# A change to a kernel

A Trainium2 kernel in Tile. Each change is traced through the code before it is run; then its result is given, and at the end why.

## The inputs

From the reference program:

~~~python
kernel_name = 'mk_pixart_seq_d2_seqx_r4_bf32a9'
~~~

The reference program's inputs, by name, type and shape:

~~~text
x: float32 [8, 512, 256]
cond_1024: float32 [8, 256]
ctx_768: float32 [8, 64, 192]
L0_xcond_adaln_w: float32 [2304, 256]
L0_xcond_adaln_b: float32 [2304]
L0_xcond_qn_w: float32 [16]
L0_xcond_qn_b: float32 [16]
L0_xcond_kn_w: float32 [16]
L0_xcond_kn_b: float32 [16]
L0_xcond_ca_in_w: float32 [768, 256]
L0_xcond_ca_in_b: float32 [768]
L0_xcond_ca_out_w: float32 [256, 256]
L0_xcond_ca_out_b: float32 [256]
L0_xcond_cond_w: float32 [256, 192]
L0_xcond_cond_b: float32 [256]
L0_xcond_w1: float32 [1024, 256]
L0_xcond_w3: float32 [1024, 256]
L0_xcond_w2: float32 [256, 1024]
L1_xcond_ln1_w: float32 [256]
L1_xcond_ln1_b: float32 [256]
L1_xcond_g1_w: float32 [256, 256]
L1_xcond_g1_b: float32 [256]
L1_xcond_b1_w: float32 [256, 256]
L1_xcond_b1_b: float32 [256]
L1_xcond_ln2_w: float32 [256]
L1_xcond_ln2_b: float32 [256]
L1_xcond_g2_w: float32 [256, 256]
L1_xcond_g2_b: float32 [256]
L1_xcond_b2_w: float32 [256, 256]
L1_xcond_b2_b: float32 [256]
L1_xcond_sa_wq: float32 [256, 1024]
L1_xcond_sa_wkv: float32 [256, 2048]
L1_xcond_sa_wo: float32 [1024, 256]
L1_xcond_sa_bo: float32 [256]
L1_xcond_ca_lnc_w: float32 [192]
L1_xcond_ca_lnc_b: float32 [192]
L1_xcond_ca_wq: float32 [256, 1024]
L1_xcond_ca_wkv: float32 [192, 2048]
L1_xcond_ca_wo: float32 [1024, 256]
L1_xcond_ca_bo: float32 [256]
L1_xcond_ff_w1: float32 [256, 1024]
L1_xcond_ff_b1: float32 [1024]
L1_xcond_ff_w2: float32 [1024, 256]
L1_xcond_ff_b2: float32 [256]
~~~

## The kernel

This version passes the check below. Parts that the changes do not touch are left out, as marked.

~~~python
from contextlib import ExitStack
import numpy as np
import concourse.bass as bass
import concourse.tile as tile
from concourse import mybir
from concourse.masks import make_identity
from concourse._compat import with_exitstack
F32 = mybir.dt.float32
I32 = mybir.dt.int32
AF = mybir.ActivationFunctionType
ALU = mybir.AluOpType
AX = mybir.AxisListType
ENG = mybir.EngineType
B, N, D, H, T, CD, FF = 8, 512, 256, 16, 64, 192, 1024
P = 128
NT = N // P
EPS0, EPS1 = 1e-6, 1e-5
HD0, HD1 = D // H, 64
DX = D + HD0
NPAIR = H // 2
_COLS = {}
_n = 0
for _name, _w in (("qw", 1), ("qb", 1), ("kw", 1), ("kb", 1), ("bq", 2), ("bk", 2), ("condb", 2),
                  ("ln1w", 2), ("ln1b", 2), ("ln2w", 2), ("ln2b", 2), ("lncw", 2), ("lncb", 2),
                  ("ffb1", 8), ("mask", 8), ("parity", 2)):
    _COLS[_name] = (_n, _n + _w)
    _n += _w
NCOL = _n
_ROWS = {n: (i * D, (i + 1) * D) for i, n in enumerate(("bv", "cab0", "sabo", "cabo", "ffb2"))}
SH_SA, SC_SA, G_SA, SH_CA, SC_CA, G_CA, SH_FF, SC_FF, G_FF = (i * D for i in range(9))
BOUND = 1e18
class Block:
    def __init__(self, scores, values):
        self.scores, self.values = scores, values
        self.before, self.after = [], []
def run_blocks(blocks, beside=None):
    beside = dict(beside or {})
    for fn in beside.pop(-1, []):
        fn()
    early, late = {}, {}
    for i, bl in enumerate(blocks):
        for lead, fn in bl.before:
            early.setdefault(max(i - lead, 0), []).append(fn)
        for lag, fn in bl.after:
            late.setdefault(i + 1 + lag, []).append(fn)
    i = 0
    while i <= len(blocks) or any(k >= i for k in (*late, *beside)):
        for fn in early.get(i, []):
            fn()
        if i < len(blocks):
            for fn in blocks[i].scores:
                fn()
        if 1 <= i <= len(blocks):
            for fn in blocks[i - 1].values:
                fn()
        for fn in (*late.get(i, []), *beside.get(i, [])):
            fn()
        i += 1
def fast_path(ctx: ExitStack, tc: tile.TileContext, a: dict, out: bass.AP):
    nc = tc.nc
    const = ctx.enter_context(tc.tile_pool(name="const", bufs=1))
    xpool = ctx.enter_context(tc.tile_pool(name="xpool", bufs=1))
    small = ctx.enter_context(tc.tile_pool(name="small", bufs=4))
    dram = ctx.enter_context(tc.tile_pool(name="dram", bufs=2, space=bass.MemoryType.DRAM))
    psum = ctx.enter_context(tc.tile_pool(name="psum", bufs=2, space=bass.MemoryType.PSUM))
# ... lines 66 to 71 left out
        return psum.tile([P, 512], F32, tag="D", name="ps_D", bufs=1)
    def bank_x():
        turns[0] += 1
        n = turns[0] % (2 + len(extra))
        if n < len(extra):
            return extra[n]()
        return psum.tile([P, 512], F32, tag="X", name="ps_X", bufs=2)
    extra.append(bank_d)
    def mm(o, lhsT, rhs, start=True, stop=True):
        nc.tensor.matmul(o, lhsT, rhs, start=start, stop=stop)
    ident = const.tile([P, P], F32, name="ident")
    make_identity(nc, ident)
    ones = const.tile([1, P], F32, name="ones")
    nc.gpsimd.memset(ones, 1.0)
    mhalf = const.tile([P, 64], F32, name="mhalf")
    nc.gpsimd.memset(mhalf, -0.5)
    cols = const.tile([P, NCOL], F32, name="cols")
# ... lines 89 to 91 left out
    chk = const.tile([P, 2, 128], F32, name="chk")
    nc.vector.memset(chk, 1.0)
# ... lines 94 to 97 left out
    def col(name):
        lo, hi = _COLS[name]
        return cols[:, lo:hi]
    def row(name):
        lo, hi = _ROWS[name]
        return rows[:, lo:hi]
    checks = [0]
    def check(src):
        c = checks[0]
        checks[0] += 1
        for i, op in enumerate((ALU.max, ALU.min)):
            nc.vector.tensor_reduce(chk[:, i, c : c + 1], src, AX.X, op)
    xs = [xpool.tile([P, NT, D], F32, name=f"x{b}") for b in range(B)]
    def load_x(b):
        nc.sync.dma_start(xs[b], a["x"][b].rearrange("(t p) d -> p t d", p=P))
    def load_w(name, place, p=P):
        w = wpool.tile([P, 2048], F32, tag=f"w{place}", name=f"w_{name}", bufs=1)
        k = a[name].shape[0] // p
# ... lines 116 to 127 left out
    def rstd_of(var, n, eps):
        r = small.tile([P, 64], F32, tag="rstd", name="rstd")
        nc.vector.tensor_scalar_add(r[:, :n], var, eps)
        nc.gpsimd.tensor_tensor(r[:, :n], r[:, :n], mhalf[:, :n], ALU.pow)
        return r
    def layernorm(dst, src, eps, parts=NT, width=D):
        st = small.tile([P, NT, 6], F32, tag="st", name="st")
        mv = small.tile([P, NT, 2], F32, tag="mv", name="mv")
        for t in range(parts):
            nc.vector.bn_stats(st[:, t, :], src[:, t, :])
            nc.vector.bn_aggr(mv[:, t, :], st[:, t, :])
        r = rstd_of(mv[:, :parts, 1], parts, eps)
        for t in range(parts):
            nc.vector.tensor_scalar(dst[:, t, :width], src[:, t, :], mv[:, t, 0:1], r[:, t : t + 1],
                                    ALU.subtract, ALU.mult)
    l0 = ctx.enter_context(ExitStack())
    keep0 = l0.enter_context(tc.tile_pool(name="keep0", bufs=1))
    modT = keep0.tile([P, 8, B], F32, name="modT")
    w_q0 = keep0.tile([P, 2, D], F32, name="w_q0")
    w_o0 = keep0.tile([P, 2, D], F32, name="w_o0")
    kb0 = keep0.tile([P, 2, B, 2, T], F32, name="kb0")
    vb0 = keep0.tile([P, B, NPAIR, 2, HD0], F32, name="vb0")
    qk_cols = keep0.tile([P, 2], F32, name="qk_cols")
    modd = dram.tile([B, 9 * D], F32, name="modd")
    sa0 = l0.enter_context(ExitStack())
    wk = sa0.enter_context(tc.tile_pool(name="sa0", bufs=2, side="right"))
    hs = [wk.tile([P, NT, H, 32], F32, name=f"h{i}", bufs=1) for i in range(2)]
# ... lines 155 to 245 stand in the diff
            mm(ps[:, :D], kvT[:, kc, t * P : (t + 1) * P], wv0[:, kc, :], kc == 0, kc == 1)
        pv = ps[:, :D].rearrange("p (h e d) -> p h e d", e=2, d=HD0)
        bv = row("bv").rearrange("p (h e d) -> p h e d", e=2, d=HD0)
        for i in range(2):
            r = slice(T * i, T * i + T)
# ... lines 251 to 261 stand in the diff
                                        ALU.add, ALU.mult)
                nc.vector.tensor_scalar(bm[:, k, :], gbT[:, lo + k, :], 1.0, col(wb)[:, k : k + 1],
                                        ALU.add, ALU.mult)
                nc.vector.tensor_tensor(bm[:, k, :], bm[:, k, :], gbT[:, lo + 2 + k, :], ALU.add)
    ctx_z = sp.tile([P, 4, CD], F32, name="ctx_z")
    def context1():
        for k in range(2):
            ps = bank_x()
            for t in range(4):
                nc.tensor.transpose(ps[:96, t * P : (t + 1) * P], ctx_z[:, t, k * 96 : (k + 1) * 96], ident)
            nc.vector.tensor_scalar(ctxzT[:, k, :], ps[:96, :], col("lncw")[:96, k : k + 1],
                                    col("lncb")[:96, k : k + 1], ALU.mult, ALU.add)
    def spread(dst, b, lo, n):
        nc.sync.dma_start(dst, modd[b : b + 1, lo : lo + n].to_broadcast([P, n]))
    def transposed(pool, z, b, am, bm, bufs=2):
        hT = pool.tile([P, 2, N], F32, tag="hT", name="hT", bufs=bufs)
        for k in range(2):
            ps = bank_x()
            for t in range(NT):
                nc.tensor.transpose(ps[:, t * P : (t + 1) * P], z[:, t, k * P : (k + 1) * P], ident)
            nc.scalar.activation(hT[:, k, :], ps, AF.Identity, bias=bm[:, k, b : b + 1], scale=am[:, k, b : b + 1])
        return hT
    def normed(pool, b, eps):
        z = pool.tile([P, NT, D], F32, tag="z", name="z", bufs=1)
        layernorm(z, xs[b], eps)
        return z
    def add_row(b, r):
        nc.gpsimd.tensor_tensor(xs[b], xs[b], r[:, None, :].to_broadcast([P, NT, D]), ALU.add)
# ... lines 290 to 293 left out
        ps = bank_x()
# ... lines 295 to 297 left out
    def add_to(b):
        def take(qp, ps):
            x = xs[b][:, 2 * qp : 2 * qp + 2, :]
            nc.vector.tensor_tensor(x, ps, x, ALU.add)
        return take
    def add_gated(pool, b, gate):
        def take(qp, ps):
            tmp = pool.tile([P, 2, D], F32, tag="tmp", name="tmp", bufs=1)
            nc.vector.tensor_tensor(tmp, ps, gate[:, None, :].to_broadcast([P, 2, D]), ALU.mult)
            x = xs[b][:, 2 * qp : 2 * qp + 2, :]
            nc.vector.tensor_tensor(x, x, tmp, ALU.add)
        return take
    def flat(d):
        v = d.rearrange({2: "h n -> (h n)", 3: "j e n -> (j e n)"}[len(d.shape)])
        return v.rearrange("(p i) -> p i", p=P)
    blocks = []
    beside = {}
    def at(i, fn):
        beside.setdefault(max(i, -1), []).append(fn)
    CYCLE = H + 2
    X0, X1 = 9, 13
# ... lines 319 to 367 stand in the diff
            lo = c * P + par * HD0
            for t in range(NT):
                nc.tensor.transpose(ps[:, t * P : (t + 1) * P], s["z"][:, t, lo : lo + P], ident)
            q = wk.tile([P, N], F32, tag="q", name="q", bufs=2)
            k = wk.tile([P, N], F32, tag="k", name="k", bufs=2)
            nc.scalar.activation(q, ps, AF.Identity, bias=qk_cols[:, 1:2], scale=qk_cols[:, 0:1])
            nc.vector.tensor_scalar(k, ps, col("kw"), col("kb"), ALU.mult, ALU.add)
            s[g] = (q, k)
        def block(g, kt):
            c, par = divmod(g, 2)
            pr = {}
            def score():
                q, k = s[g]
                pss = [bank_s() for _ in range(2)]
                for j in range(4):
                    r = slice(32 * j, 32 * j + HD0)
                    mm(pss[j // 2][:, j % 2, :], k[r, kt * P : (kt + 1) * P], q[r, :])
                for u in range(2):
                    pr[u] = wk.tile([P, 2, N], F32, tag="p", name="p", bufs=4)
                    nc.scalar.activation(pr[u], pss[u], AF.Exp, scale=HD0 ** -0.5)
            def value():
                if kt == 0:
                    s["o", g] = bank_o()
                for j in range(4):
                    mm(s["o", g][32 * j : 32 * j + 32, :], s["h"][:, kt, 8 * c + 2 * j + par, :], pr[j // 2][:, j % 2, :],
# ... lines 393 to 398 left out
        def group_back(g):
            c, par = divmod(g, 2)
# ... lines 401 to 403 left out
            for t in range(NT):
                nc.tensor.transpose(ps[:, t * P : (t + 1) * P], s["oT", g][:, t * P : (t + 1) * P], ident)
            o = s["attn"][:, :, c * P : (c + 1) * P].rearrange("p t (j e d) -> p t j e d", j=4, e=2)[:, :, :, par, :]
            i = ps.rearrange("p (t j e) -> p t j e", t=NT, j=4)
            inv = small.tile([P, NT, 4], F32, tag="inv", name="inv")
            den = small.tile([P, NT, 4], F32, tag="den", name="den")
            nc.vector.tensor_copy(den, i[:, :, :, HD0])
            nc.vector.reciprocal(inv, den)
            nc.vector.tensor_tensor(o, i[:, :, :, 0:HD0], inv[:, :, :, None].to_broadcast([P, NT, 4, HD0]), ALU.mult)
            check(inv.rearrange("p t j -> p (t j)"))
            if g == 3:
                at_, x = s["attn"], xs[b]
                gate = s["bc"][:, None, 2 * D : 3 * D].to_broadcast([P, NT, D])
                nc.gpsimd.tensor_tensor(at_, at_, gate, ALU.mult)
                nc.gpsimd.tensor_tensor(x, x, at_, ALU.add)
        n = 0
        for g in range(4):
            for kt in range(NT):
                while n in (X0, X1):
                    n += 1
                i = base + n
# ... lines 425 to 441 stand in the diff
                            at(i - 4, lambda c=c: head_scale(c))
                if kt == 0:
                    at(i - 2, lambda g=g: queries_keys(g))
                if kt == NT - 1:
                    at(i + 1, lambda g=g: group_end(g))
                    at(i + 2, lambda g=g: group_back(g))
                n += 1
    def batch2(b):
        s = {}
        base = CYCLE * (b + 1)
        def prepare():
            s["gate"] = gate = wk2.tile([P, D], F32, tag="gate", name="gate", bufs=3)
            spread(gate, b, G_CA, D)
            s["z"] = normed(wk2, b, EPS0)
            gb = wk2.tile([P, D], F32, tag="gb", name="gb", bufs=1)
            nc.gpsimd.tensor_tensor(gb, gate, row("cab0"), ALU.mult)
            add_row(b, gb)
        def turn():
            s["hT"] = transposed(wk2, s["z"], b, modT[:, 2:4, :], modT[:, 0:2, :])
        def queries(c):
# ... lines 462 to 465 left out
            nc.vector.tensor_scalar_add(q, ps, col("bq")[:, c : c + 1])
        def block(c):
            def score():
                pss = [bank_s() for _ in range(2)]
                for j in range(4):
                    r = slice(32 * j, 32 * j + 32)
                    mm(pss[j // 2][:, j % 2, :], kb0[r, c, b, :, :].rearrange("p e t -> p (e t)"), s[c][r, :])
                for u in range(2):
                    s["p", c, u] = p = wk.tile([P, 2, N], F32, tag="p", name="p", bufs=4)
                    nc.scalar.activation(p, pss[u], AF.Exp, scale=HD0 ** -0.5)
            def value():
                o = bank_x()
                for j in range(4):
                    mm(o[32 * j : 32 * j + 32, :], vb0[:, b, 4 * c + j, :, :].rearrange("p e d -> p (e d)"),
# ... lines 480 to 493 left out
        def inverse(c):
# ... lines 495 to 500 left out
            nc.sync.dma_start(rb, rd.rearrange("j e n -> (j e) n")[:, None, :].to_broadcast([8, HD0, N]))
# ... lines 502 to 507 left out
        for c, n in enumerate((X0, X1)):
            blocks[base + n] = block(c)
            at(base + n + 3, lambda c=c: inverse(c))
            at(base + n + 5, lambda c=c: scaled(c))
        for qp in range(2):
            at(base + CYCLE + 1 + qp, lambda qp=qp: project_out(qp, lambda k: s["oT", k], w_o0, 2,
                                                            add_gated(wk2, b, s["gate"])))
    def batch3(b):
        s = {}
        base = CYCLE * (b + 2) + (3 if b in (B - 3, B - 2) else 0)
        def prepare():
            s["gate"] = gate = wk3.tile([P, D], F32, tag="gate3", name="gate3")
            spread(gate, b, G_FF, D)
            s["z"] = normed(wk2, b, EPS0)
        def turn():
            s["hT"] = transposed(wk2, s["z"], b, modT[:, 6:8, :], modT[:, 4:6, :])
        def up(f):
            if f == 0:
                s["hid"] = wk3.tile([P, 8, N], F32, tag="hid", name="hid", bufs=1)
            fs = slice(f * P, (f + 1) * P)
# ... lines 528 to 534 left out
            nc.scalar.activation(t, pss[0], AF.Tanh, scale=0.5)
            nc.vector.scalar_tensor_tensor(t, t, 1.0, pss[0], ALU.add, ALU.mult)
            nc.vector.tensor_tensor(s["hid"][:, f, :], pss[1], t, ALU.mult)
        def down(t):
            qp, j = divmod(t, 2)
            if j == 0:
                s["ps"] = bank_x()
            project_tile(s["ps"], j, lambda k: s["hid"][:, k, :], w_2, 8, t)
            if j == 1:
                add_gated(wk2, b, s["gate"])(qp, s["ps"].rearrange("p (j d) -> p j d", j=2))
        at(base + 5, prepare)
        at(base + 7, turn)
        for f in range(8):
            at(base + 8 + f, lambda f=f: up(f))
        for t in range(4):
            at(base + 16 + t, lambda t=t: down(t))
    blocks = [Block([], []) for _ in range(CYCLE * (B + 2))]
# ... lines 552 to 565 stand in the diff
        t1 = wk.tile([P, N], F32, tag="t1", name="t1")
        t2 = wk.tile([P, N], F32, tag="t2", name="t2")
        t1, t2 = (t[:, :].rearrange("p (j n) -> p j n", n=shape[-1]) for t in (t1, t2))
        nc.vector.tensor_tensor(t1, ps, c.to_broadcast(shape), ALU.mult)
        for i in range(2):
            src, d = slice(64 * i, 64 * i + 64), slice(64 - 64 * i, 128 - 64 * i)
            nc.vector.tensor_tensor(t2[d], ps[src], sn[src].to_broadcast([64, *shape[1:]]), ALU.mult)
        nc.gpsimd.tensor_tensor(dst, t1, t2, ALU.add)
    kv1_stack = ExitStack()
    kv1 = {}
    def open_keys1():
        kv1["pool"] = pool = kv1_stack.enter_context(tc.tile_pool(name="kv1", bufs=2))
        kv1["w"] = w = pool.tile([96, 2, H * HD1], F32, name="w_ck", bufs=1)
        load_k(w, a["ca_wk2"], 96)
        for n in ("rope_c", "rope_s2"):
            kv1[n] = t = pool.tile([P, T], F32, name=f"t_{n}", bufs=1)
            nc.sync.dma_start(t, a[n][:, 0:T])
    def keys1(p):
# ... lines 584 to 593 stand in the diff
        nonlocal wk2
        sp_stack.close()
        wk2 = l0.enter_context(tc.tile_pool(name="ca0", bufs=2))
        open_keys1()
    def open_ff():
        nonlocal wk3, w_1, w_3, w_2
        kv1_stack.close()
        wk3 = l0.enter_context(tc.tile_pool(name="ff0", bufs=2))
        w_1, w_3, w_2 = (wk3.tile([P, k, n // k], F32, tag=name, name=name, bufs=1)
                         for name, k, n in (("w_1", 2, 2048), ("w_3", 2, 2048), ("w_2", 8, 2048)))
        for w, name in ((w_1, "w1T"), (w_3, "w3T"), (w_2, "w2T")):
            load_k(w, a[name])
    def open_block1():
        nonlocal wpool, nk, rope_c, rope_s, w_sq, w_sk, w_sv, w_so
        sa0.close()
        wpool = ctx.enter_context(tc.tile_pool(name="wpool", bufs=5, side="right"))
        nk = ctx.enter_context(tc.tile_pool(name="nk", bufs=1, side="right"))
        rope_c, rope_s = load_table("rope_c", "c"), load_table("rope_s4", "s")
        w_sq = load_w("sa_wq4", 0)
        w_sk = load_w("sa_wk4", 1)
        w_sv = load_w("sa_wv", 2)
        w_so = load_w("sa_wo", 3)
    def first_norm():
        nonlocal ready
        ready = normed(nk, 0, EPS1)
        add_row(0, row("sabo"))
    def first_turn():
        nonlocal ready
        ready = transposed(nk, ready, 0, a1, b1, 1)
# ... lines 623 to 637 stand in the diff
    kvs = []
    def kv_first():
        w = wpool.tile([P, 2, NPAIR, 2, T], F32, tag="w4", name="kv", bufs=1)
        kvs.append((w[:, 0], w[:, 1]))
        return kvs[0]
    def load_kb(b):
        for i in range(4):
            r = slice(32 * i, 32 * i + 32)
            nc.sync.dma_start(kvs[b % 2][0][r, :, i % 2, :], k_d[r, :, b, :])
    def load_vb(b):
        for e in range(2):
            r = slice(64 * e, 64 * e + 64)
# ... lines 650 to 654 left out
        ps = bank_x()
# ... lines 656 to 660 left out
    with tc.tile_pool(name="ph4", bufs=2) as wk:
        NG = H // 4
# ... lines 663 to 665 left out
        def last(slot, fn):
            steps.setdefault(slot, []).append(fn)
        def batch4(b):
            s = {}
            base = 2 * NG * b
            def rows_():
                s["z"] = normed(nk, b, EPS1)
# ... lines 673 to 675 left out
            def values(half, ts):
                if ts[0] == 0:
                    s["v", half] = wk.tile([P, NT, 512], F32, tag="v", name="v")
                for t in ts:
                    ps = bank_x()
                    for k in range(2):
                        mm(ps, s["hT"][:, k, t * P : (t + 1) * P], w_sv[:, k, half * 512 : (half + 1) * 512],
                           k == 0, k == 1)
                    nc.scalar.copy(s["v", half][:, t, :], ps)
            def turned(g, w, tag, pss=None):
                even, odd = pss or (bank_x(), bank_x())
                for e, ps in enumerate((even, odd)):
# ... lines 688 to 694 left out
                nc.gpsimd.tensor_tensor(r[0], ec, os, ALU.subtract)
# ... lines 696 to 700 left out
            def score(g, kt):
                pss = [bank_s() for _ in range(2)]
                for e in range(2):
                    for j in range(4):
                        r = slice(32 * j, 32 * j + 32)
                        mm(pss[j // 2][:, j % 2, :], s["k", g][e][r, kt * P : (kt + 1) * P], s["q", g][e][r, :],
                           e == 0, e == 1)
                for u in range(2):
                    s["p", g, kt, u] = pr = wk.tile([P, 2, N], F32, tag="p", name="p", bufs=6)
                    nc.scalar.activation(pr, pss[u], AF.Exp, scale=HD1 ** -0.5)
# ... lines 711 to 754 left out
            def inverse_back(g):
                d = s["inv", g]
                for u in range(2):
                    s["rb", g, u] = rb = wk.tile([P, N], F32, tag="rb", name="rb", bufs=3)
                    for e in range(2):
                        queue(g).dma_start(rb[64 * e : 64 * e + 64, :],
                                           d[2 * u + e : 2 * u + e + 1, :].to_broadcast([64, N]))
            def scaled(g, engines=None):
                for u, eng in enumerate(engines or [nc.gpsimd] * 2):
                    o = s["oT", 2 * g + u]
                    eng.tensor_tensor(o, o, s["rb", g, u], ALU.mult)
            def out_tiles(qp):
                project_out(qp, lambda k: s["oT", k], w_so, 8, add_to(b))
            if b:
                last(base - 5, rows_)
                last(base - 3, turn)
                last(base - 3, lambda: queries(0))
                last(base - 2, lambda: values(0, (0, 1)))
                last(base - 2, lambda: keys(0))
# ... lines 774 to 832 left out
        with tc.manual_schedule(engines={ENG.PE, ENG.DVE, ENG.Activation, ENG.Pool}):
# ... lines 834 to 836 left out
    with tc.tile_pool(name="ph5", bufs=2) as wk:
        w_f1 = load_w("ff_w1", 1)
        w_f2 = load_w("ff_w2", 3)
        kvs.append(tuple(wk.tile([P, NPAIR, 2, T], F32, name=n, bufs=1) for n in ("kb", "vb")))
        turned_rows = {0: ready}
        def rows_(i):
# ... lines 843 to 877 left out
        def sums(b, half):
# ... lines 879 to 888 left out
            s["rec", half] = rec = wk.tile([P, 8 * N // P], F32, tag="rec", name="rec")
# ... lines 890 to 911 left out
            project_tile(s["ps"], t % 2, lhsT, w, 8, t)
# ... lines 913 to 1005 left out
        with tc.manual_schedule(engines={ENG.PE, ENG.DVE, ENG.Activation, ENG.Pool}):
# ... lines 1007 to 1011 left out
        self.before, self.after = [], []
# ... lines 1013 to 1034 left out
def general_path(ctx: ExitStack, tc: tile.TileContext, a: dict, out: bass.AP):
    nc = tc.nc
    const = ctx.enter_context(tc.tile_pool(name="const", bufs=1))
    xpool = ctx.enter_context(tc.tile_pool(name="xpool", bufs=1))
    wpool = ctx.enter_context(tc.tile_pool(name="wpool", bufs=7))
    small = ctx.enter_context(tc.tile_pool(name="small", bufs=4))
# ... lines 1041 to 1049 left out
    def bank_x():
        return bank("X", 2)
    def mm(o, lhsT, rhs, start=True, stop=True):
        nc.tensor.matmul(o, lhsT, rhs, start=start, stop=stop)
    ident = const.tile([P, P], F32, name="ident")
# ... lines 1055 to 1057 left out
    ones = const.tile([1, P], F32, name="ones")
    nc.gpsimd.memset(ones, 1.0)
    cols = const.tile([P, NCOL], F32, name="cols")
# ... lines 1061 to 1065 left out
    def col(name):
        lo, hi = _COLS[name]
        return cols[:, lo:hi]
    def row(name):
        lo, hi = _ROWS[name]
        return rows[:, lo:hi]
    xs = [xpool.tile([P, NT, D], F32, name=f"x{b}") for b in range(B)]
    def load_x(b):
        nc.sync.dma_start(xs[b], a["x"][b].rearrange("(t p) d -> p t d", p=P))
# ... lines 1075 to 1090 left out
    def layernorm(dst, src, eps, parts=NT, width=D):
        st = small.tile([P, NT, 6], F32, tag="st", name="st")
        mv = small.tile([P, NT, 2], F32, tag="mv", name="mv")
        for t in range(parts):
            nc.vector.bn_stats(st[:, t, :], src[:, t, :])
            nc.vector.bn_aggr(mv[:, t, :], st[:, t, :])
        r = rstd_of(mv[:, :parts, 1], parts, eps)
        for t in range(parts):
            nc.vector.tensor_scalar(dst[:, t, :width], src[:, t, :], mv[:, t, 0:1], r[:, t : t + 1],
                                    ALU.subtract, ALU.mult)
    l0 = ctx.enter_context(ExitStack())
    keep0 = l0.enter_context(tc.tile_pool(name="keep0", bufs=1))
    selb = keep0.tile([B, B, P], F32, name="selb")
    mod = keep0.tile([B, 9 * D], F32, name="mod")
    modT = keep0.tile([P, 8, B], F32, name="modT")
    kvT = keep0.tile([P, 2, B * T], F32, name="kvT")
    kT0 = keep0.tile([P, 2, B * T], F32, name="kT0")
    wv0 = keep0.tile([P, 2, D], F32, name="wv0")
    with tc.tile_pool(name="setup", bufs=1) as sp:
        cT = sp.tile([P, 2, B], F32, name="cT")
# ... lines 1111 to 1113 left out
        adaw = sp.tile([P, 2, 9 * D], F32, name="adaw")
        for lo, hi in ((0, 3 * D), (3 * D, 9 * D)):
            nc.sync.dma_start(adaw[:, :, lo:hi], a["adaln_wT"][:, lo:hi].rearrange("(k p) f -> p k f", p=P))
        load_x(0)
        ctx_in = sp.tile([P, 4, CD], F32, name="ctx_in")
        nc.sync.dma_start(ctx_in, a["ctx"].rearrange("(t p) d -> p t d", p=P))
        ctxT = sp.tile([96, 2, B * T], F32, name="ctxT")
        nc.sync.dma_start(ctxT, a["ctxT"].rearrange("(k p) t -> p k t", p=96))
        condw = sp.tile([96, 2, D], F32, name="condw")
        nc.sync.dma_start(condw, a["cond_wT"].rearrange("(k p) f -> p k f", p=96))
        wk0 = sp.tile([P, 2, D], F32, name="wk0")
# ... lines 1125 to 1128 left out
        gbw = sp.tile([P, 2, 4 * D], F32, name="gbw")
# ... lines 1130 to 1135 left out
        scT = sp.tile([P, 2, B], F32, name="scT")
        nc.scalar.activation(scT, cT, AF.Silu)
        def linear_rows(dst, xT, w, bias, width):
            for lo in range(0, width, 512):
                n = min(512, width - lo)
                ps = bank_x()
                for kc in range(2):
                    mm(ps[:B, :n], xT[:, kc, :], w[:, kc, lo : lo + n], kc == 0, False)
                mm(ps[:B, :n], ones[:, :B], bias[:, lo : lo + n], False, True)
                nc.scalar.copy(dst[:, lo : lo + n], ps[:B, :n])
        def to_columns(dst, src, chunks):
            ps = bank_t()
            for i, lo in enumerate(chunks):
                nc.tensor.transpose(ps[:, i * B : (i + 1) * B], src[:, lo : lo + P], ident[:B, :B])
            nc.vector.tensor_copy(dst.rearrange("p c b -> p (c b)"), ps[:, : len(chunks) * B])
# ... lines 1151 to 1153 left out
        for lo in (2, 6):
# ... lines 1155 to 1159 left out
            nc.vector.tensor_scalar_add(kvT[:, m, :], ps, col("condb")[:, m : m + 1])
# ... lines 1161 to 1164 left out
            nc.vector.tensor_scalar_add(kT0[:, m, :], ps, col("bk")[:, m : m + 1])
        gb = sp.tile([B, 4 * D], F32, name="gb")
        linear_rows(gb, cT, gbw, gbb, 4 * D)
        gbT = sp.tile([P, 8, B], F32, name="gbT")
        to_columns(gbT, gb, [k * P for k in range(8)])
        for (am, bm, lo, w, wb) in ((a1, b1, 0, "ln1w", "ln1b"), (a2, b2, 4, "ln2w", "ln2b")):
# ... lines 1171 to 1176 left out
        ctx_z = sp.tile([P, 4, CD], F32, name="ctx_z")
# ... lines 1178 to 1190 left out
    def spread(dst, b, lo, n):
        ps = bank_x()
        mm(ps[:, :n], selb[:, b, :], mod[:, lo : lo + n])
        nc.scalar.copy(dst, ps[:, :n])
    def softmax_rows(ps, p, den):
        nm = small.tile([P, 1], F32, tag="nm", name="nm")
        nc.vector.tensor_reduce(nm, ps, AX.X, ALU.max, negate=True)
        nc.scalar.activation(p, ps, AF.Exp, bias=nm, accum_out=den)
# ... lines 1199 to 1201 left out
        nc.vector.tensor_reduce(nm, sv, AX.X, ALU.max, negate=True)
# ... lines 1203 to 1209 left out
        ps = bank_t()
# ... lines 1211 to 1234 left out
    with tc.tile_pool(name="ph1", bufs=2) as wk:
        items = []
        def batch1(b):
            s = {}
            def norm():
                bc = wk.tile([P, 3 * D], F32, tag="bc", name="bc")
                spread(bc[:, 0 : 2 * D], b, SH_SA, 2 * D)
                spread(bc[:, 2 * D : 3 * D], b, G_SA, D)
                h = wk.tile([P, NT, DX], F32, tag="h", name="h")
                nc.gpsimd.memset(h[:, :, D:DX], 0.0)
                layernorm(h, xs[b], EPS0)
                hx = h[:, :, 0:D]
                nc.gpsimd.tensor_tensor(hx, hx, bc[:, None, D : 2 * D].to_broadcast([P, NT, D]), ALU.mult)
                nc.gpsimd.tensor_tensor(hx, hx, bc[:, None, 0:D].to_broadcast([P, NT, D]), ALU.add)
                z = wk.tile([P, NT, DX], F32, tag="zx", name="zx")
                nc.gpsimd.memset(z[:, :, D:DX], 0.0)
                hv = hx.rearrange("p t (h d) -> p t h d", d=HD0)
                zv = z[:, :, 0:D].rearrange("p t (h d) -> p t h d", d=HD0)
                mean = small.tile([P, NT, H], F32, tag="mean", name="mean", bufs=2)
                nc.vector.tensor_reduce(mean, hv, AX.X, ALU.add)
                nc.vector.tensor_scalar_mul(mean, mean, 1.0 / HD0)
                nc.vector.tensor_tensor(zv, hv, mean[:, :, :, None].to_broadcast([P, NT, H, HD0]), ALU.subtract)
                sq = wk.tile([P, NT, D], F32, tag="tok", name="sq")
                nc.scalar.activation(sq, z[:, :, 0:D], AF.Square)
                var = small.tile([P, NT, H], F32, tag="var", name="var", bufs=2)
                nc.vector.tensor_reduce(var, sq.rearrange("p t (h d) -> p t h d", d=HD0), AX.X, ALU.add)
                nc.vector.tensor_scalar_mul(var, var, 1.0 / HD0)
                r = rstd_of(var.rearrange("p t h -> p (t h)"), NT * H, EPS0)
                rv = r.rearrange("p (t h) -> p t h", t=NT)
                nc.vector.tensor_tensor(zv, zv, rv[:, :, :, None].to_broadcast([P, NT, H, HD0]), ALU.mult)
                s.update(bc=bc, h=h, z=z)
            def queries_keys(g):
                c, par = divmod(g, 2)
# ... lines 1268 to 1276 left out
            def head(g, j):
                c, par = divmod(g, 2)
                hd = 8 * c + 2 * j + par
# ... lines 1280 to 1313 left out
            def group_back(g):
                c, par = divmod(g, 2)
# ... lines 1316 to 1321 left out
                if g == 3:
                    at, x = s["attn"], xs[b]
                    gate = s["bc"][:, None, 2 * D : 3 * D].to_broadcast([P, NT, D])
# ... lines 1325 to 1336 left out
        qk_cols = keep0.tile([P, 2], F32, name="qk_cols")
# ... lines 1338 to 1344 left out
    with tc.tile_pool(name="ph2", bufs=2) as wk:
        items = []
        def batch2(b):
            s = {}
            def prepare():
                gate = wk.tile([P, D], F32, tag="gate", name="gate", bufs=3)
# ... lines 1351 to 1406 left out
                nc.vector.tensor_tensor(tmp, ps, s["gate"][:, None, :].to_broadcast([P, 2, D]), ALU.mult)
# ... lines 1408 to 1420 left out
    with tc.tile_pool(name="ph3", bufs=2) as wk:
        def prepare3(b):
            gate = wk.tile([P, D], F32, tag="gate", name="gate")
# ... lines 1424 to 1426 left out
        for b in range(B):
            gate, hT = ready
# ... lines 1429 to 1452 left out
    def rope(wk, ps, c, sn, shape, sums):
# ... lines 1454 to 1457 left out
        for i in range(4):
            src = slice(32 * i, 32 * i + 32)
# ... lines 1460 to 1463 left out
        ps = bank_x()
# ... lines 1465 to 1475 left out
    with tc.tile_pool(name="ph4", bufs=2) as wk:
        items = []
        def batch4(b):
            s = {}
            def norm():
                s["hT"] = normed_T(wk, xs[b], b, EPS1, a1, b1)
            def values(half, ts):
                if ts[0] == 0:
                    s["v", half] = wk.tile([P, NT, 512], F32, tag="v", name="v", bufs=3)
# ... lines 1485 to 1544 left out
    with tc.tile_pool(name="ph5", bufs=2) as wk:
        items = []
        def batch5(b):
            s = {}
            def norm():
                s["hT"] = normed_T(wk, xs[b], b, EPS1, a1, b1)
# ... lines 1551 to 1611 left out
    with tc.tile_pool(name="ph6", bufs=2) as wk:
# ... lines 1613 to 1635 left out
def _layout(inputs):
# ... lines 1637 to 1665 left out
    cols = np.zeros((P, NCOL), f)
    def put(name, v):
        lo, hi = _COLS[name]
# ... lines 1669 to 1704 left out
~~~

## The check

Each version is built for the chip and then run in the instruction-level simulator with its race detector on. The run must end, and the outputs must be finite and agree with the reference within bounds. A version can fail by a data race, a semaphore race, a deadlock, NaN or inf, wrong values, a read of memory that it has not written, or a refusal by the build. The simulator fills memory that was never written with NaN and refuses most reads of bytes that still belong to an earlier tile. Tile gives a tile its slot at its first write; tiles of one tag take their slots in the order in which the code first writes them, while other ready work may be reordered; a deadlock over slots is found when the kernel is built.

## Change 1, to the kernel above

~~~diff
--- before.py
+++ after.py
@@ -155,91 +155,109 @@
     sp_stack = ExitStack()
     sp = sp_stack.enter_context(tc.tile_pool(name="setup", bufs=1))
     cT = sp.tile([P, 2, B], F32, name="cT")
-    nc.sync.dma_start(cT, a["cT"].rearrange("(k p) b -> p k b", p=P))
-    mod = sp.tile([B, 9 * D], F32, name="mod")
-    nc.sync.dma_start(mod, a["adaln_b"].to_broadcast([B, 9 * D]))
     adaw = sp.tile([P, 2, 9 * D], F32, name="adaw")
-    def load_k(dst, src, p=P):
-        nc.sync.dma_start(dst, src.rearrange("(k p) f -> p k f", p=p))
-    load_k(adaw[:, :, 0 : 2 * D], a["adaln_wT"][:, 0 : 2 * D])
-    load_x(0)
-    nc.sync.dma_start(cols, a["cols"])
-    load_k(adaw[:, :, 2 * D : 3 * D], a["adaln_wT"][:, 2 * D : 3 * D])
-    load_k(adaw[:, :, 3 * D :], a["adaln_wT"][:, 3 * D :])
+    scT = sp.tile([P, 2, B], F32, name="scT")
+    sc32 = sp.tile([P, 2, 32], F32, name="sc32")
+    c32 = sp.tile([P, 2, 32], F32, name="c32")
+    sc0 = sp.tile([P, 2, P], F32, name="sc0")
+    mod = sp.tile([P, 768], F32, name="mod")
+    gb = sp.tile([P, D], F32, name="gb")
     ctxT = sp.tile([96, 2, B * T], F32, name="ctxT")
     condw = sp.tile([96, 2, D], F32, name="condw")
     wk0 = sp.tile([P, 2, D], F32, name="wk0")
     wv0 = sp.tile([P, 2, D], F32, name="wv0")
-    gb = sp.tile([B, 4 * D], F32, name="gb")
     gbw = sp.tile([P, 2, 4 * D], F32, name="gbw")
     ctx_in = sp.tile([P, 4, CD], F32, name="ctx_in")
+    def load_k(dst, src, p=P):
+        nc.sync.dma_start(dst, src.rearrange("(k p) f -> p k f", p=p))
     def load_rest():
         load_k(ctxT, a["ctxT"], 96)
         load_k(condw, a["cond_wT"], 96)
+        for j in range(4):
+            nc.sync.dma_start(gb[32 * j : 32 * j + B, :], a["gb_b"][:, D * j : D * j + D].to_broadcast([B, D]))
         nc.sync.dma_start(ctx_in, a["ctx"].rearrange("(t p) d -> p t d", p=P))
         load_k(wk0, a["wkT"])
+        load_x(1)
         load_k(wv0, a["wvT"])
         nc.sync.dma_start(rows, a["rows"].to_broadcast([P, 5 * D]))
-        nc.sync.dma_start(gb, a["gb_b"].to_broadcast([B, 4 * D]))
         load_k(gbw, a["gb_w"])
         load_k(w_q0, a["wqT"])
         load_k(w_o0, a["woT"])
-        for b in range(1, B):
+        for b in range(2, B):
             load_x(b)
-    scT = sp.tile([P, 2, B], F32, name="scT")
-    nc.scalar.activation(scT, cT, AF.Tanh, scale=0.5)
-    nc.vector.scalar_tensor_tensor(scT, scT, 1.0, cT, ALU.add, ALU.mult)
-    nc.vector.tensor_scalar_mul(scT, scT, 0.5)
-    def linear_rows(dst, xT, w, lo, n):
-        ps = bank_x()
-        for kc in range(2):
-            mm(ps[:B, :n], xT[:, kc, :], w[:, kc, lo : lo + n], kc == 0, kc == 1)
-        nc.vector.tensor_tensor(dst[:, lo : lo + n], ps[:B, :n], dst[:, lo : lo + n], ALU.add)
-    def to_columns(dst, src, chunks):
-        ps = bank_x()
-        for i, lo in enumerate(chunks):
-            nc.tensor.transpose(ps[:, i * B : (i + 1) * B], src[:, lo : lo + P], ident[:B, :B])
-        nc.vector.tensor_copy(dst.rearrange("p c b -> p (c b)"), ps[:, : len(chunks) * B])
     def awake(n):
         ps = bank_s()
         for _ in range(n):
             mm(ps[:, 0, 0:256], ident, chk.rearrange("p i c -> p (i c)"))
-    awake(4)
-    linear_rows(mod, scT, adaw, 0, 512)
-    nc.vector.tensor_scalar_add(mod[:, SC_SA : SC_SA + D], mod[:, SC_SA : SC_SA + D], 1.0)
     first_mod = bank_x()
-    mm(first_mod, ones, mod[0:1, 0 : 2 * D])
-    linear_rows(mod, scT, adaw, 512, 256)
-    nc.sync.dma_start(modd[:, 0 : 3 * D], mod[:, 0 : 3 * D])
-    awake(13)
-    for h in hs:
-        nc.gpsimd.memset(h, 0.0)
-        nc.gpsimd.memset(h[:, :, :, HD0 : HD0 + 1], 1.0)
-    nc.vector.tensor_copy(qk_cols, cols[:, 0:2])
+    ms = ExitStack()
+    ms.enter_context(tc.manual_schedule(engines={ENG.PE, ENG.DVE, ENG.Activation, ENG.Pool}))
+    nc.sync.dma_start(cT, a["cT"].rearrange("(k p) b -> p k b", p=P))
+    for k in range(2):
+        nc.scalar.dma_start(adaw[:, k, 0 : 2 * D], a["adaln_wT"][k * P : (k + 1) * P, 0 : 2 * D])
+    for t in range(NT):
+        nc.sync.dma_start(xs[0][:, t, :], a["x"][0][t * P : (t + 1) * P, :])
+    nc.vector.memset(mod, 0.0)
+    nc.vector.memset(gb, 0.0)
+    nc.gpsimd.memset(hs[0][:, :, :, HD0 + 1 : 32], 0.0)
+    nc.gpsimd.memset(hs[0][:, :, :, HD0 : HD0 + 1], 1.0)
+    nc.gpsimd.memset(sc32, 0.0)
+    nc.gpsimd.memset(c32, 0.0)
+    for j in range(4):
+        nc.sync.dma_start(mod[32 * j : 32 * j + B, 0 : 2 * D],
+                          a["adaln_b"][:, 2 * D * j : 2 * D * j + 2 * D].to_broadcast([B, 2 * D]))
+    nc.sync.dma_start(mod[0:B, 2 * D :], a["adaln_b"][:, 8 * D :].to_broadcast([B, D]))
+    nc.sync.dma_start(cols, a["cols"])
+    load_k(adaw[:, :, 2 * D :], a["adaln_wT"][:, 2 * D :])
+    nc.scalar.activation(scT, cT, AF.Tanh, scale=0.5)
+    nc.vector.scalar_tensor_tensor(scT, scT, 1.0, cT, ALU.add, ALU.mult)
+    nc.vector.tensor_scalar_mul(scT, scT, 0.5)
+    nc.vector.tensor_copy(sc0, scT[:, :, 0:1].to_broadcast([P, 2, P]))
+    awake(6)
+    for k in range(2):
+        mm(first_mod, sc0[:, k, :], adaw[:, k, 0 : 2 * D], k == 0, False)
+    mm(first_mod, ones, mod[0:1, 0 : 2 * D], False, False)
+    mm(first_mod[:, D : 2 * D], ones, chk[0:1].rearrange("p i c -> p (i c)"), False, True)
+    awake(16)
     def modulation():
-        for lo in range(3 * D, 9 * D, 512):
-            linear_rows(mod, scT, adaw, lo, 512)
-        nc.vector.tensor_scalar_mul(mod[:, G_FF : G_FF + D], mod[:, G_FF : G_FF + D], 0.5)
-        nc.sync.dma_start(modd[:, 3 * D :], mod[:, 3 * D :])
-        to_columns(modT, mod, [lo + k * P for lo in (SH_CA, SC_CA, SH_FF, SC_FF) for k in range(2)])
-        for lo in (2, 6):
-            nc.vector.tensor_scalar_add(modT[:, lo : lo + 2, :], modT[:, lo : lo + 2, :], 1.0)
+        ps = bank_x()
+        for k in range(2):
+            for j in range(4):
+                mm(ps[32 * j : 32 * j + 32, :], sc32[:, k, :], adaw[:, k, 2 * D * j : 2 * D * j + 2 * D], k == 0, k == 1)
+        nc.vector.tensor_tensor(mod[:, 0 : 2 * D], ps, mod[:, 0 : 2 * D], ALU.add)
+        nc.vector.tensor_scalar_add(mod[0:B, D : 2 * D], mod[0:B, D : 2 * D], 1.0)
+        for j in range(4):
+            nc.sync.dma_start(modd[:, 2 * D * j : 2 * D * j + 2 * D], mod[32 * j : 32 * j + B, 0 : 2 * D])
+    def modulation_end():
+        ps = bank_x()
+        for k in range(2):
+            mm(ps[:32, :D], sc32[:, k, :], adaw[:, k, 8 * D :], k == 0, k == 1)
+        last = mod[0:32, 2 * D :]
+        nc.vector.tensor_tensor(last, ps[:32, :D], last, ALU.add)
+        nc.vector.tensor_scalar_mul(last, last, 0.5)
+        nc.sync.dma_start(modd[:, 8 * D :], mod[0:B, 2 * D :])
+    def modulation_columns():
+        ps = bank_x()
+        for c in range(4):
+            nc.tensor.transpose(ps[:, c * P : (c + 1) * P], mod[:, c * P : (c + 1) * P], ident)
+        v = ps.rearrange("p (c j r) -> p c j r", c=4, j=4)
+        nc.vector.tensor_copy(modT[:, 0:2, :], v[:, 2:4, 1, 0:B])
+        nc.vector.tensor_scalar_add(modT[:, 2:4, :], v[:, 0:2, 2, 0:B], 1.0)
+        nc.vector.tensor_copy(modT[:, 4:6, :], v[:, 0:2, 3, 0:B])
+        nc.vector.tensor_scalar_add(modT[:, 6:8, :], v[:, 2:4, 3, 0:B], 1.0)
     kvT = sp.tile([P, 2, B * T], F32, name="kvT")
-    def context0():
-        nc.gpsimd.memset(vb0, 0.0)
-        for m in range(2):
-            ps = bank_x()
-            for kc in range(2):
-                mm(ps, condw[:, kc, m * P : (m + 1) * P], ctxT[:, kc, :], kc == 0, kc == 1)
-            nc.vector.tensor_scalar_add(kvT[:, m, :], ps, col("condb")[:, m : m + 1])
-    def keys0():
-        for m in range(2):
-            ps = bank_x()
-            for kc in range(2):
-                mm(ps, wk0[:, kc, m * P : (m + 1) * P], kvT[:, kc, :], kc == 0, kc == 1)
-            for e in range(2):
-                nc.vector.tensor_scalar(kb0[:, m, :, e, :], ps.rearrange("p (b t) -> p b t", b=B),
-                                        col("bk")[:, m : m + 1], col("parity")[:, e : e + 1], ALU.add, ALU.mult)
+    def context0(m):
+        ps = bank_x()
+        for kc in range(2):
+            mm(ps, condw[:, kc, m * P : (m + 1) * P], ctxT[:, kc, :], kc == 0, kc == 1)
+        nc.vector.tensor_scalar_add(kvT[:, m, :], ps, col("condb")[:, m : m + 1])
+    def keys0(m):
+        ps = bank_x()
+        for kc in range(2):
+            mm(ps, wk0[:, kc, m * P : (m + 1) * P], kvT[:, kc, :], kc == 0, kc == 1)
+        for e in range(2):
+            nc.vector.tensor_scalar(kb0[:, m, :, e, :], ps.rearrange("p (b t) -> p b t", b=B),
+                                    col("bk")[:, m : m + 1], col("parity")[:, e : e + 1], ALU.add, ALU.mult)
     def values0(t):
         ps = bank_x()
         for kc in range(2):
@@ -251,11 +269,20 @@
             for e in range(2):
                 nc.vector.tensor_tensor(vb0[T * e : T * e + T, 2 * t + i, :, e, :], pv[r, :, e, :], bv[r, :, e, :],
                                         ALU.add)
+    gbT = sp.tile([P, 8, B], F32, name="gbT")
     def modulation1():
-        for lo in range(0, 4 * D, 512):
-            linear_rows(gb, cT, gbw, lo, 512)
-        gbT = sp.tile([P, 8, B], F32, name="gbT")
-        to_columns(gbT, gb, [k * P for k in range(8)])
+        ps = bank_x()
+        for k in range(2):
+            for j in range(4):
+                mm(ps[32 * j : 32 * j + 32, :D], c32[:, k, :], gbw[:, k, D * j : D * j + D], k == 0, k == 1)
+        nc.vector.tensor_tensor(gb, ps[:, :D], gb, ALU.add)
+    def modulation1_columns():
+        ps = bank_x()
+        for k in range(2):
+            nc.tensor.transpose(ps[:, k * P : (k + 1) * P], gb[:, k * P : (k + 1) * P], ident)
+        nc.vector.tensor_copy(gbT.rearrange("p (j k) b -> p k j b", j=4),
+                              ps[:, :D].rearrange("p (k j r) -> p k j r", k=2, j=4)[:, :, :, 0:B])
+    def modulation1_end():
         for (am, bm, lo, w, wb) in ((a1, b1, 0, "ln1w", "ln1b"), (a2, b2, 4, "ln2w", "ln2b")):
             for k in range(2):
                 nc.vector.tensor_scalar(am[:, k, :], gbT[:, lo + k, :], 1.0, col(w)[:, k : k + 1],
@@ -319,49 +346,53 @@
     def batch1(b):
         s = {}
         base = CYCLE * b
-        def norm(half=None):
-            if not half:
-                s["bc"] = bc = wk.tile([P, 3 * D], F32, tag="bc", name="bc")
+        def parts(v, c, par):
+            hd = slice(8 * c, 8 * c + 8) if par is None else slice(8 * c + par, 8 * c + 8, 2)
+            return v.rearrange("p t (h d) -> p t h d", d=HD0)[:, :, hd]
+        def norm():
+            s["bc"] = bc = wk.tile([P, 3 * D], F32, tag="bc", name="bc")
+            s["h"] = hs[b % 2]
+            s["hv"] = s["h"][:, :, :, 0:HD0]
+            s["ln"] = ln = wk.tile([P, NT, D], F32, tag="ln", name="ln", bufs=1)
+            layernorm(ln, xs[b], EPS0)
+            if b:
                 spread(bc, b, SH_SA, 3 * D)
-                s["h"] = hs[b % 2]
-                s["hv"] = s["h"][:, :, :, 0:HD0]
-                s["ln"] = ln = wk.tile([P, NT, D], F32, tag="ln", name="ln", bufs=1)
-                layernorm(ln, xs[b], EPS0)
-            lo, n = (0, D) if half is None else (half * P, P)
-            eng, rows_ = (nc.gpsimd, s["bc"]) if b else (nc.vector, first_mod)
-            ln = s["ln"][:, :, lo : lo + n]
-            eng.tensor_tensor(ln, ln, rows_[:, None, D + lo : D + lo + n].to_broadcast([P, NT, n]), ALU.mult)
-            lv = ln.rearrange("p t (h d) -> p t h d", d=HD0)
-            shift = rows_[:, lo : lo + n].rearrange("p (h d) -> p h d", d=HD0)
-            eng.tensor_tensor(s["hv"][:, :, lo // HD0 : (lo + n) // HD0], lv,
-                              shift[:, None].to_broadcast([P, NT, n // HD0, HD0]), ALU.add)
-        def head_centre(c):
-            if c == 0:
-                s["z"] = wk.tile([P, NT, DX], F32, tag="zx", name="zx", bufs=1)
-                nc.gpsimd.memset(s["z"][:, :, D:DX], 0.0)
-            hv = s["hv"][:, :, 8 * c : 8 * c + 8]
-            z = s["z"][:, :, c * P : (c + 1) * P]
-            zv = z.rearrange("p t (h d) -> p t h d", d=HD0)
-            sh = [P, NT, 8]
-            mean = small.tile(sh, F32, tag="mean", name="mean", bufs=2)
+                nc.gpsimd.tensor_tensor(ln, ln, bc[:, None, D : 2 * D].to_broadcast([P, NT, D]), ALU.mult)
+                shift = bc[:, 0:D].rearrange("p (h d) -> p h d", d=HD0)
+                nc.gpsimd.tensor_tensor(s["hv"], ln.rearrange("p t (h d) -> p t h d", d=HD0),
+                                        shift[:, None].to_broadcast([P, NT, H, HD0]), ALU.add)
+        def first_modulated(c, par=None):
+            lv = parts(s["ln"], c, par)
+            n = lv.shape[2]
+            hv = s["hv"][:, :, 8 * c : 8 * c + 8] if par is None else s["hv"][:, :, 8 * c + par : 8 * c + 8 : 2]
+            sh, sc = (parts(first_mod[:, None, i * D : (i + 1) * D], c, par).to_broadcast([P, NT, n, HD0])
+                      for i in range(2))
+            nc.vector.tensor_tensor(lv, lv, sc, ALU.mult)
+            nc.vector.tensor_tensor(hv, lv, sh, ALU.add)
+        def head_rows():
+            s["z"] = wk.tile([P, NT, DX], F32, tag="zx", name="zx", bufs=1)
+            nc.gpsimd.memset(s["z"][:, :, D:DX], 0.0)
+        def head_centre(c, par=None):
+            hv = s["hv"][:, :, 8 * c : 8 * c + 8] if par is None else s["hv"][:, :, 8 * c + par : 8 * c + 8 : 2]
+            sh = [P, NT, hv.shape[2]]
+            mean = small.tile(sh, F32, tag=f"mean{sh[2]}", name="mean", bufs=2)
             nc.vector.tensor_reduce(mean, hv, AX.X, ALU.add)
             nc.vector.tensor_scalar_mul(mean, mean, 1.0 / HD0)
-            nc.vector.tensor_tensor(zv, hv, mean[:, :, :, None].to_broadcast([*sh, HD0]), ALU.subtract)
-        def head_var(c):
-            sh = [P, NT, 8]
-            sq = s["ln"][:, :, c * P : (c + 1) * P]
-            nc.scalar.activation(sq, s["z"][:, :, c * P : (c + 1) * P], AF.Square)
-            s["var", c] = var = small.tile(sh, F32, tag="var", name="var", bufs=2)
-            nc.vector.tensor_reduce(var, sq.rearrange("p t (h d) -> p t h d", d=HD0), AX.X, ALU.add)
+            nc.vector.tensor_tensor(parts(s["z"][:, :, 0:D], c, par), hv,
+                                    mean[:, :, :, None].to_broadcast([*sh, HD0]), ALU.subtract)
+        def head_var(c, par=None):
+            sq, z = parts(s["ln"], c, par), parts(s["z"][:, :, 0:D], c, par)
+            sh = [P, NT, z.shape[2]]
+            nc.scalar.activation(sq, z, AF.Square)
+            s["var", c, par] = var = small.tile(sh, F32, tag=f"var{sh[2]}", name="var", bufs=2)
+            nc.vector.tensor_reduce(var, sq, AX.X, ALU.add)
             nc.vector.tensor_scalar(var, var, 1.0 / HD0, EPS0, ALU.mult, ALU.add)
-        def head_scale(c, par=None):
-            hd = slice(0, 8) if par is None else slice(par, 8, 2)
-            n = 8 if par is None else 4
-            zv = s["z"][:, :, c * P : (c + 1) * P].rearrange("p t (h d) -> p t h d", d=HD0)[:, :, hd]
-            r = small.tile([P, NT, n], F32, tag=f"rstd0{n}", name="rstd0", bufs=2)
+        def head_scale(c, par=None, eng=None):
+            var, z = s["var", c, par], parts(s["z"][:, :, 0:D], c, par)
+            n = z.shape[2]
             half = mhalf[:, 0 : NT * n].rearrange("p (t h) -> p t h", t=NT)
-            nc.gpsimd.tensor_tensor(r, s["var", c][:, :, hd], half, ALU.pow)
-            nc.gpsimd.tensor_tensor(zv, zv, r[:, :, :, None].to_broadcast([P, NT, n, HD0]), ALU.mult)
+            nc.gpsimd.tensor_tensor(var, var, half, ALU.pow)
+            (eng or nc.gpsimd).tensor_tensor(z, z, var[:, :, :, None].to_broadcast([P, NT, n, HD0]), ALU.mult)
         def queries_keys(g):
             c, par = divmod(g, 2)
             ps = bank_x()
@@ -425,17 +456,29 @@
                 blocks[i] = block(g, kt)
                 if g == 0 and kt == 0:
                     if b == 0:
-                        at(-1, lambda: norm(0))
-                        at(-1, lambda: head_centre(0))
-                        at(-1, lambda: head_var(0))
-                        at(-1, lambda: head_scale(0, 0))
-                        at(0, lambda: head_scale(0, 1))
-                        at(0, lambda: norm(1))
-                        at(0, lambda: head_centre(1))
-                        at(1, lambda: head_var(1))
-                        at(1, lambda: head_scale(1))
+                        def before():
+                            norm()
+                            nc.vector.tensor_copy(qk_cols, cols[:, 0:2])
+                            head_rows()
+                            first_modulated(0, 0)
+                            head_centre(0, 0)
+                            head_var(0, 0)
+                            head_scale(0, 0, nc.vector)
+                        def gate():
+                            spread(s["bc"][:, 2 * D : 3 * D], b, G_SA, D)
+                        at(-1, before)
+                        at(0, lambda: first_modulated(0, 1))
+                        at(0, lambda: head_centre(0, 1))
+                        at(1, lambda: head_var(0, 1))
+                        at(1, lambda: head_scale(0, 1))
+                        at(2, lambda: first_modulated(1))
+                        at(3, lambda: head_centre(1))
+                        at(4, lambda: head_var(1))
+                        at(4, lambda: head_scale(1))
+                        at(6, gate)
                     else:
                         at(i - 10, norm)
+                        at(i - 6, head_rows)
                         for c in range(2):
                             at(i - 6, lambda c=c: head_centre(c))
                             at(i - 5, lambda c=c: head_var(c))
@@ -552,14 +595,26 @@
     for b in range(B):
         batch1(b)
     at(-1, load_rest)
+    at(0, lambda: nc.vector.tensor_copy(sc32[:, :, 0:B], scT))
     at(1, modulation)
-    at(3, context0)
-    at(5, keys0)
-    for t in range(4):
-        at(7 + t, lambda t=t: values0(t))
-    at(12, modulation1)
-    at(5, lambda: layernorm(ctx_z, ctx_in, EPS1, 4, CD))
-    at(14, context1)
+    at(3, modulation_columns)
+    at(3, modulation_end)
+    at(4, lambda: context0(0))
+    at(5, lambda: context0(1))
+    at(6, lambda: nc.gpsimd.memset(vb0, 0.0))
+    at(7, lambda: keys0(0))
+    at(8, lambda: keys0(1))
+    for h in hs[1:]:
+        at(5, lambda h=h: nc.gpsimd.memset(h[:, :, :, HD0 + 1 : 32], 0.0))
+        at(5, lambda h=h: nc.gpsimd.memset(h[:, :, :, HD0 : HD0 + 1], 1.0))
+    for t, i in enumerate((9, 9, 11, 12)):
+        at(i, lambda t=t: values0(t))
+    at(9, lambda: layernorm(ctx_z, ctx_in, EPS1, 4, CD))
+    at(12, lambda: nc.vector.tensor_copy(c32[:, :, 0:B], cT))
+    at(13, modulation1)
+    at(13, context1)
+    at(14, modulation1_columns)
+    at(15, modulation1_end)
     k_d = dram.tile([P, NPAIR, B, T], F32, name="k_d", bufs=1)
     v_d = dram.tile([P, NPAIR, B, T], F32, name="v_d", bufs=1)
     def rope_pair(wk, ps, c, sn, shape, dst):
@@ -584,10 +639,11 @@
         ps = bank_x()
         for k in range(2):
             mm(ps, kv1["w"][:, k, p * P : (p + 1) * P], ctxzT[:, k, :], k == 0, k == 1)
-        q = kv1["pool"].tile([P, N], F32, tag="q", name="q")
+        kv1[p] = q = kv1["pool"].tile([P, N], F32, tag="q", name="q", bufs=3)
         rope_pair(kv1["pool"], ps.rearrange("p (j n) -> p j n", j=B), kv1["rope_c"][:, None, :], kv1["rope_s2"][:, None, :],
                   [P, B, T], q.rearrange("p (j n) -> p j n", j=B))
-        nc.sync.dma_start(k_d[:, p], q.rearrange("p (b t) -> p b t", b=B))
+    def store_keys1(p):
+        nc.sync.dma_start(k_d[:, p], kv1[p].rearrange("p (b t) -> p b t", b=B))
     wk2 = wk3 = w_1 = w_3 = w_2 = None
     wpool = nk = rope_c = rope_s = w_sq = w_sk = w_sv = w_so = ready = None
     def open_cross():
@@ -623,15 +679,16 @@
     at(CYCLE, open_cross)
     for p in range(NPAIR):
         at(CYCLE + 2 + 2 * p, lambda p=p: keys1(p))
-    at(2 * CYCLE, open_ff)
+        at(CYCLE + 5 + 2 * p, lambda p=p: store_keys1(p))
+    at(2 * CYCLE + 2, open_ff)
     at(CYCLE * B + X1 + 3, open_block1)
     at(CYCLE * (B + 1) + 10, first_norm)
     at(CYCLE * (B + 1) + 12, first_turn)
     for b in range(B):
         batch2(b)
         batch3(b)
-    with tc.manual_schedule(engines={ENG.PE, ENG.DVE, ENG.Activation, ENG.Pool}):
-        run_blocks(blocks, beside)
+    run_blocks(blocks, beside)
+    ms.close()
     l0.close()
     extra.clear()
     cross = {}
~~~

### Trace

1. The diff, hunk by hunk.
 - Setup: `mod` becomes [128,768] and `gb` [128,256], both packed in four 32-row quadrants. New tiles are `sc32`, `c32` and `sc0`. `first_mod` is now computed directly from `sc0` and `adaw`. `manual_schedule` opens early through `ms`, and the `hs` memsets are narrowed and split.
 - `modulation`, `modulation_end` and `modulation_columns`: quadrant matmuls into one X or D bank, with transposes into `modT`. `context0` and `keys0` are split by m.
 - `modulation1` is split in three, with `gbT` hoisted.
 - `batch1`: a `parts` helper, `head_rows`, and `first_modulated`, `head_centre`, `head_var` and `head_scale` with an optional parity. New tags are `mean4/8` and `var4/8`.
 - Batch 0 slots are reordered, and so are the slots of the setup functions.
 - `keys1` is split from `store_keys1`, with `q` bufs=3. `open_ff` moves to slot 38.
 - `run_blocks` is now inside `ms`.

2. `first_mod`. `mm(first_mod, sc0[:, k, :], adaw[:, k, 0 : 2 * D], k == 0, False)` puts batch 0's row on all 128 partitions. `mod[0:1, 0:2D]` adds the bias chunk j=0 and `chk[0:1]` adds 256 ones to the scale half. `chk` holds 1.0 from its memset, and the first `check` comes later, in `group_back`. Only the first matmul has start, and it covers the whole bank. `stop` is set only on the last, half-width matmul. The Trainium skill's PSUM page says the last-matmul flag has no observable effect, so the sum is right.

3. Are the modulation chunks placed correctly? Row group j holds columns 2Dj to 2Dj+2D: j=1 is G_SA, SH_CA; j=2 is SC_CA, G_CA; j=3 is SH_FF, SC_FF. `modT[:, 0:2]` takes c=2,3 of j=1, which is SH_CA. 2:4 takes c=0,1 of j=2, which is SC_CA. 4:6 and 6:8 take j=3. Each matches its consumer in `batch2` and `batch3`. The 1.0 on `mod[0:B, D:2D]` is SC_SA. `modulation_end` halves G_FF as before.

4. Do the quadrant matmuls clear each other? Each j starts its own group at partitions 32j with M=32. The same page gives the zero region as bank × written quadrants, so the four groups are independent. All 128 partitions of `ps` are written before the full-height add. `mod`, `gb`, `sc32` and `c32` are zeroed first, so the unused rows of `mod` and `gb` are finite when transposed.

5. `gbT`: chunk 2j+k comes from row group j, columns k·128, through `"p (j k) b -> p k j b"`. Both sides are [128,2,4,8], so the mapping holds. `c32` gets `cT` at slot 12, `modulation1` runs at 13, the columns at 14 and the end at 15. `sp` closes at slot 18, after all of them.

6. PSUM life of `first_mod`: it is read last by `first_modulated(1)` at slot 2. That call is registered at g=0, ahead of `queries_keys(1)` in the same slot, so the DVE readers are queued before the next X request. Between them stand `queries_keys(0)` and one bank for `modulation`. X has two slots and D one. The initial turn count is in left-out lines, but no cycle appears.

7. Keys: `keys1(p)` at 20+2p and its store at 23+2p. The last store is at 37, before `open_ff` at 38. The fourth `q` (slot 26) follows the first store (23). `batch3(0)` first uses `wk3` at 41. No use after close.

8. SBUF shrinks: `mod` goes from 9216 to 3072 bytes a partition and `gb` from 4096 to 1024, while the additions are 256+256+1024.

9. Batch 0's `z`, who writes before the first read. In slot -1, `before` calls `head_rows()`, which makes `z` and only does `nc.gpsimd.memset(s["z"][:, :, D:DX], 0.0)`, columns 256 to 271. Then `head_centre(0, 0)` writes `parts(s["z"][:, :, 0:D], c, par)`, with `slice(8 * c + par, 8 * c + 8, 2)` = heads 0, 2, 4, 6. These are columns 0–15, 32–47, 64–79 and 96–111. `head_scale(0, 0, nc.vector)` touches the same heads.

10. What reads next? `at(i - 2, lambda g=g: queries_keys(g))` with i=0 clamps to slot -1, registered after `before`. It transposes `s["z"][:, t, lo : lo + P]` with lo=0: columns 0–127, heads 0 to 7. Heads 1, 3, 5, 7 are first written by `head_centre(0, 1)` at slot 0. Could the order be the other way? The read comes first in program order, so the later write must wait for it; no schedule fills those columns in time.

11. Was this so before? The removed `head_centre(0)` wrote all eight heads, `slice(8*c, 8*c+8)`, and only the scaling was split by parity. The change removed the write that covered the odd columns.

12. Second instance: `queries_keys(1)` at slot 2 reads columns 16–143. Columns 128–143 are head 8, written by `head_centre(1)`, formerly at slot 0 and now at slot 3. They are unwritten again.

13. Can the bytes hold anything? `zx` has bufs=1 and this is its first tile; `sa0` is the first pool printed on the right side. So the bytes were never written and read as NaN.

14. Does the NaN reach an output? In the transpose each input column becomes one output row, so NaN stays in partitions 16–31, 48–63 and so on. The activation to `q` and the `tensor_scalar` to `k` process all 128 partitions, NaN rows included. The scores take `r = slice(32 * j, 32 * j + HD0)`, the even-head rows only, so the final values would not be harmed. The fault is the transpose of unwritten columns, whose NaN the activation to `q` and the `tensor_scalar` to `k` then read.

15. Other batches: for b>0 `head_centre(c)` for both c runs at i-6, four slots before the first `queries_keys`. They are covered. `bc` of batch 0 is written only in its gate third at slot 6, and only that third is read, at g == 3.

16. Weighing: layouts, banks, slots and pool lifetimes close. The one fault is certain on every schedule and met in the first group: transposes of `z` columns that nothing has written. The forecast is a failure as a read of unwritten memory, which may show itself as NaN on the way. The remaining chance of passing is that the NaN lands only in rows no score uses.

Verdict before the run: it reads memory that it has not written, or goes out of bounds (chance of passing: 30 in 100).

### Result

The version produced NaN or inf.

~~~text
NonfiniteError: ps_X_227 has 32768 nan elements, 50%
~~~

## Trying a fix

Steps 9 to 14 found this fault. The 32768 NaN elements of `ps_X_227` are 64 partitions times 512 columns, half of [128, 512]: heads 1, 3, 5 and 7. Step 12's head 8 needs the same cure, so batch 0's `head_rows` should fill all of `z`.

~~~diff
--- before.py
+++ after.py
@@ -372,5 +372,5 @@
         def head_rows():
             s["z"] = wk.tile([P, NT, DX], F32, tag="zx", name="zx", bufs=1)
-            nc.gpsimd.memset(s["z"][:, :, D:DX], 0.0)
+            nc.gpsimd.memset(s["z"][:, :, (D if b else 0) : DX], 0.0)
         def head_centre(c, par=None):
             hv = s["hv"][:, :, 8 * c : 8 * c + 8] if par is None else s["hv"][:, :, 8 * c + par : 8 * c + 8 : 2]
~~~

The memset precedes every write and transpose of batch 0's `z`, so `queries_keys(0)` and `queries_keys(1)` read zeros in the columns not yet computed, and the scores skip those rows. No tile or bank is added. `head_centre(0, 0)` gains a wait on Pool, whose earlier work does not depend on it. The remaining risk is a second fault that the early stop hid, in the packed modulation or in left-out lines. Chance of passing: 86 in 100.

The patched version passed the check.

The run confirms that with batch 0's `z` zeroed no NaN remains and no hidden fault shows; it was not run on a chip. The patch cures the read, since every transposed byte now has a defined value, and keeps every slot of the change. It adds one order: `head_centre(0, 0)` now waits for the memset on Pool. By the code no score uses the rows that these columns fill, so the patch satisfies the check and mends no value that a chip would get wrong. By the code, columns 0 to 143 and `D:DX` would be enough, because `head_centre(1)` writes the others before `queries_keys(2)`; no run tested that.

## Why change 1 failed

The deciding rule is the check's: memory never written holds NaN, and a transpose reads its whole width. Before the change, `head_centre(0)` and `head_centre(1)` wrote all eight heads of their halves before the transposes that needed them. By the code, `score` takes only `r = slice(32 * j, 32 * j + HD0)`, so on a chip the leftover bytes would reach rows that no score uses; only the checker objects.

The trace in hindsight. The forecast of a failure by this read was right, though the verdict named the class of unwritten reads and the check reported NaN. Steps 9 and 10 decided it. The check met the read as NaN in a PSUM tile, which step 14 had followed through the transpose, and this bears out step 13. Step 8 is false: "the additions are 256+256+1024" leaves out the `kv1` tile `q`, which goes to `bufs=3`, one more [128, 512] F32 slot of 2048 bytes a partition, in a pool opened after `sp` closes. Step 6 could not see the left-out turn count; the patched version keeps that order of banks and met no deadlock. Step 12's second instance is covered in the patched version by the same memset; the rows it fills, 112 to 127, are also unused.

To carry over. When a whole-width write is split into interleaved halves, or one half is moved later, list every column that the next whole-width read takes, a transpose for example, and see that each is already written. This check asks it even of columns whose result no score uses, once a later instruction reads that result, as the activation to `q` does here.
